# A change to a kernel

A Trainium2 kernel in raw Bass. Each change is traced through the code before it is run; then its result is given, and at the end why.

## The inputs

From the reference program:

~~~python
kernel_name = 'mk_gnn_ffn_d4_gnn_r8_32a928'
~~~

The reference program's inputs, by name, type and shape:

~~~text
x: float32 [256, 768]
src: int32 [4096]
dst: int32 [4096]
edge_type_3: int32 [4096]
L0_gnn_query_embs: float32 [8, 64, 768]
L0_gnn_W_rel1: float32 [3, 768, 768]
L0_gnn_W_root1: float32 [768, 768]
L0_gnn_b1: float32 [768]
L0_gnn_W_rel2: float32 [3, 768, 768]
L0_gnn_W_root2: float32 [768, 768]
L0_gnn_b2: float32 [768]
L0_gnn_Wg: float32 [768, 1536]
L0_gnn_bg: float32 [768]
L0_gnn_Wq: float32 [768, 1536]
L0_gnn_bq: float32 [768]
L0_ffn_g1: float32 [768]
L0_ffn_b1: float32 [768]
L0_ffn_g2: float32 [768]
L0_ffn_b2: float32 [768]
L0_ffn_Wr: float32 [768]
L0_ffn_br: float32 []
L0_ffn_Wq: float32 [768, 768]
L0_ffn_bq: float32 [768]
L0_ffn_Wk: float32 [768, 768]
L0_ffn_bk: float32 [768]
L0_ffn_Wv: float32 [768, 768]
L0_ffn_bv: float32 [768]
L0_ffn_Wo: float32 [768, 768]
L0_ffn_bo: float32 [768]
L0_ffn_Wm: float32 [768, 768]
L0_ffn_bm: float32 [768]
L0_ffn_W1: float32 [768, 384]
L0_ffn_bf1: float32 [384]
L0_ffn_W2: float32 [384, 768]
L0_ffn_bf2: float32 [768]
L1_gnn_W1: float32 [768, 1024]
L1_gnn_a_src1: float32 [4, 256]
L1_gnn_a_dst1: float32 [4, 256]
L1_gnn_b1: float32 [1024]
L1_gnn_g1: float32 [1024]
L1_gnn_be1: float32 [1024]
L1_gnn_Wr1: float32 [768, 1024]
L1_gnn_br1: float32 [1024]
L1_gnn_W2: float32 [1024, 768]
L1_gnn_a_src2: float32 [1, 768]
L1_gnn_a_dst2: float32 [1, 768]
L1_gnn_b2: float32 [768]
L1_gnn_g2: float32 [768]
L1_gnn_be2: float32 [768]
L1_gnn_Wr2: float32 [1024, 768]
L1_gnn_br2: float32 [768]
L1_ffn_Wr: float32 [8, 768]
L1_ffn_Wi: float32 [8, 384, 768]
L1_ffn_bi: float32 [8, 384]
L1_ffn_Wo: float32 [8, 768, 384]
L1_ffn_bo: float32 [8, 768]
L2_gnn_W1: float32 [1024, 768]
L2_gnn_att_src1: float32 [8, 128]
L2_gnn_att_dst1: float32 [8, 128]
L2_gnn_b1: float32 [1024]
L2_gnn_W2: float32 [768, 1024]
L2_gnn_att_src2: float32 [1, 768]
L2_gnn_att_dst2: float32 [1, 768]
L2_gnn_b2: float32 [768]
L2_ffn_gate_w: float32 [8, 768]
L2_ffn_gate_b: float32 [8]
L2_ffn_W1: float32 [8, 768, 768]
L2_ffn_B1: float32 [8, 768]
L2_ffn_W3: float32 [8, 768, 768]
L2_ffn_B3: float32 [8, 768]
L2_ffn_W2: float32 [8, 384, 768]
L2_ffn_B2: float32 [8, 768]
L2_ffn_Ws1: float32 [768, 768]
L2_ffn_Bs1: float32 [768]
L2_ffn_Ws3: float32 [768, 768]
L2_ffn_Bs3: float32 [768]
L2_ffn_Ws2: float32 [384, 768]
L2_ffn_Bs2: float32 [768]
L3_gnn_W: float32 [64, 64]
L3_gnn_attn_l: float32 [1, 12, 64]
L3_gnn_attn_r: float32 [1, 12, 64]
L3_gnn_W_res: float32 [64, 64]
L3_ffn_W_qkv: float32 [2304, 768]
L3_ffn_b_qkv: float32 [2304]
L3_ffn_W_gate: float32 [8, 768]
L3_ffn_b_gate: float32 [8]
L3_ffn_A: float32 [8, 16, 768]
L3_ffn_B_lora: float32 [8, 2304, 16]
L3_ffn_W_proj: float32 [768, 768]
L3_ffn_b_proj: float32 [768]
~~~

## The kernel

This version passes the check below. Parts that the changes do not touch are left out, as marked.

~~~python
from contextlib import ExitStack
import concourse.bass as bass
from concourse import mybir
P = 128
F32 = mybir.dt.float32
BF16 = mybir.dt.bfloat16
FR = mybir.dt.float32r
I32 = mybir.dt.int32
I16 = mybir.dt.int16
ALU = mybir.AluOpType
ACT = mybir.ActivationFunctionType
AX = mybir.AxisListType
N = 256
D = 768
# ... lines 15 to 22 left out
WARM = (7, 8, 8, 8, 8)
# ... lines 24 to 44 left out
def _plan():
    def rgcn(n):
        return [[("root" + n, "Wroot" + n, None, 6, "V")] + [("rel" + n + str(r), "Wrel" + n, r, 6, "V") for r in range(3)],
                [("gh" + n, "Wgh", None, 6, "V")],
# ... lines 49 to 62 stand in the diff
            main.append(("f2c" + str(e - 1), "f2W2", e - 1, 3, "V"))
        main.append(("f2b" + str(e), *(("f2W3", e) if e < 8 else ("f2Ws3", None)), 6, "V"))
    main.append(("f2c7", "f2W2", 7, 3, "V"))
    main.append(("f2c8", "f2Ws2", None, 3, "V"))
# ... lines 67 to 73 left out
        for label, name, index, n, low in part:
# ... lines 75 to 86 left out
TILES, UNITS, FIRST, CLOSER = _plan()
class Sem:
    def __init__(self, handle, step=1):
        self.handle, self.step, self.count, self.point = handle, step, 0, {}
# ... lines 91 to 93 left out
    def also(self, *name):
        if name:
            assert self.point.get(name, self.count) == self.count, name
            self.point[name] = self.count
        return self.handle, self.step
# ... lines 99 to 109 left out
    def wait_ge(self, sem, *name):
        assert name or sem is self.own
        if isinstance(self.e, Tally):
            return
        value = sem.point[name] if name else sem.count
        if value > self.seen.get(id(sem), 0):
            self.e.wait_ge(sem.handle, value)
            self.seen[id(sem)] = value
def build(nc, dr, out, qgr):
    ctx = ExitStack()
    with ctx:
# ... lines 121 to 131 left out
        X = sb("X", 1536)
        XN = sb("XN", 1536)
# ... lines 134 to 142 left out
        with nc.sbuf_tensor("pad", [P, 8192], F32), nc.sbuf_tensor("AS", [P, 3072], FR) as AS, \
                nc.sbuf_tensor("XS", [P, 3072], FR) as XS, nc.sbuf_tensor("GS", [P, 3072], FR) as GS:
# ... lines 145 to 150 left out
        pe, act, vec, pool = newsem("pe_done"), newsem("act_done"), newsem("vec_done"), newsem("pool_done")
# ... lines 152 to 154 left out
        x_in, cols_in, edges_in, query_in, lora_in, stored = (newsem(n, 16) for n in (
# ... lines 156 to 161 left out
        T, A, V, G, L = Port(pe), Port(act), Port(vec), Port(pool), Port()
        x3 = X[:, :].rearrange("p (m f) -> p m f", m=2)
        xn3 = XN[:, :].rearrange("p (m f) -> p m f", m=2)
        XT = XTt[:, :].rearrange("p (k n) -> p k n", k=KT)
        AhT = AhTt[:, :].rearrange("p (r k n) -> p r k n", r=3, k=2)
        L3, L13 = (t[:, :].rearrange("p (m s) -> p m s", m=2) for t in (LOGS, LOGS1))
        ASv, XSv, GSv = (v[:, :].rearrange("p (a k n) -> p a k n", a=2, k=6) for v in (AS, XS, GS))
        HSv = HS[:, :].rearrange("p (a k n) -> p a k n", a=2, k=8)
        GH = [GS[:, 1536 * i:1536 * (i + 1)].rearrange("p (a k n) -> p a k n", a=2, k=3) for i in range(2)]
        def col(name, i=0, n=None):
            a, w = COLS[name]
            return cp[:, a + i:a + i + (w - i if n is None else n)]
# ... lines 174 to 177 left out
        def sm(name, n):
            if name not in smalls:
                at = sum(k for _, k in smalls.values())
                assert at + n <= 2560
                smalls[name] = (at, n)
            at, k = smalls[name]
            assert k == n, name
            return SM[:, at:at + n]
        def sm2(name, n):
            return sm(name, 2 * n).rearrange("p (m e) -> p m e", m=2)
# ... lines 188 to 200 left out
        def bank_at(i, name, *free):
            for sem, *point in held.get(i, ()):
                T.wait_ge(sem, *point)
            held[i] = free
            bank_of[name] = i
            return banks[i]
# ... lines 207 to 209 left out
        def ps(*name):
            return banks[bank_of[name]]
# ... lines 212 to 214 left out
        def w_hi(i, n=1):
            return WH[:, TILES[i].pair * TILE:(TILES[i].pair + n) * TILE]
        def w_lo(i, n=1):
            return WL[:, TILES[i].pair * TILE:(TILES[i].pair + n) * TILE]
        def low(i):
            return lo if TILES[i].low == "V" else log
        def ahead(i):
            return min(TILES[i].end, i + NPAIR)
        def feed_act(upto):
            for i in range(A.fed, upto):
                t = TILES[i]
                A.wait_ge(landed[t.unit % NRAW], t.unit)
                if t.owner is not None:
                    A.wait_ge(pe, "w", t.owner)
                A.e.activation(w_hi(i), w_raw(i), ACT.Copy).then_inc(*hi("w", i))
            A.fed = max(A.fed, upto)
        def feed_vec(upto):
            for i in range(V.fed, upto):
                if TILES[i].low == "V":
                    V.wait_ge(hi, "w", i)
                    V.e.tensor_tensor(w_lo(i), w_raw(i), w_hi(i), ALU.subtract).then_inc(*lo("w", i))
            V.fed = max(V.fed, upto)
        def feed_pool(upto):
            for i in range(G.fed, upto):
                if TILES[i].low == "G":
                    G.wait_ge(hi, "w", i)
                    G.e.tensor_tensor(w_lo(i), w_raw(i), w_hi(i), ALU.subtract).then_inc(*log("w", i))
            G.fed = max(G.fed, upto)
        def load_units(upto):
            for u in range(L.fed, len(UNITS)):
# ... lines 245 to 247 left out
                src = dr[name] if index is None else dr[name][index]
# ... lines 249 to 259 left out
        def load_row(name, width, free=None, parts=None):
# ... lines 261 to 272 left out
        def three_N(wh, wl, x):
            return [(x[0], wh), (x[0], wl), (x[1], wh)]
        def mm(o, pairs, first=True, last=True, lint=False):
            n = len(pairs)
            for i, (l, r) in enumerate(pairs):
                ins = T.e.matmul(o, l, r, start=i == 0 and first, stop=i == n - 1 and last, skip_group_check=lint)
            return ins
        def tr(o, i):
            n = i.shape[0]
            return T.e.transpose(o, i, ident[0:n, 0:n])
        def xs_at(k):
            return XSv[:, 0, k, :], XSv[:, 1, k, :]
        def gs_at(k):
            return GSv[:, 0, k, :], GSv[:, 1, k, :]
        def gh_at(i):
            return lambda k: (GH[i][:, 0, k, :], GH[i][:, 1, k, :])
        def pe_gemm_T(name, t0, f0, f1, xs, free, before=None, more=None, at_=None):
            for f in range(f0, f1):
                b = bank((name, f), free(f)) if at_ is None else bank_at(at_[f % len(at_)], (name, f), free(f))
                T.wait_ge(low(t0 + f), "w", t0 + f)
                wh, wl = w_hi(t0 + f), w_lo(t0 + f)
# ... lines 294 to 302 left out
        def pe_gemm_N(name, t0, kt, nn, xs, free, before=None, more=None, wide=512, c0=0):
            i = t0
            hold = {}
            for c in range(c0, c0 + nn, 256):
                n = 2 if kt == 6 else 1
                h = c % wide
                for m in range(2):
                    if h == 0:
                        hold[m] = bank((name, c, m), free(c, m))
                    T.wait_ge(low(i + n - 1), "w", i + n - 1)
                    o = hold[m][:, h:h + 256]
                    ms = slice(m * P, (m + 1) * P)
                    for k in range(kt):
                        if before is not None and c == 0 and m == 0:
                            before(k)
                        if kt == 6:
                            wh, wl = (v.rearrange("p (t k c) -> p t k c", t=2, k=6)[:, :, k, :]
                                      for v in (w_hi(i, 2), w_lo(i, 2)))
                        else:
                            wh, wl = (v.rearrange("p (k c) -> p k c", k=kt)[:, k, :] for v in (w_hi(i), w_lo(i)))
                        x = xs(k)
                        ins = mm(o, three_N(wh, wl, (x[0][:, ms], x[1][:, ms])), k == 0, k == kt - 1 and more is None)
                    if more is not None:
                        ins = mm(o, more(m, c, c + 256), False, True)
                    ins.then_inc(*pe(name, c, m))
                for j in range(i, i + n):
                    pe.also("w", j)
                i += n
        def pe_lin8(name, t0, us, free, before, at_, between=None):
            for u in us:
                bs = [bank_at(at_[u][m], (name, u, m), free(u, m)) for m in range(2)]
                for k in range(8):
# ... lines 335 to 337 left out
                    T.wait_ge(low(i), "w", i)
                    if u == us[0]:
                        before(k)
                    wh, wl = w_hi(i)[:, j * 256:(j + 1) * 256], w_lo(i)[:, j * 256:(j + 1) * 256]
                    for m in range(2):
                        ms = slice(m * P, (m + 1) * P)
                        ins = mm(bs[m][:, 0:256], three_N(wh, wl, (HSv[:, 0, k, ms], HSv[:, 1, k, ms])), k == 0, k == 7)
                        if k == 7:
                            ins.then_inc(*pe(name, u, m))
                            if m and j == 2:
# ... lines 348 to 353 stand in the diff
            else:
                bs = [bank_at(at_[j], (name, 2 * j), *free(2 * j)) for j in range(kt // 2)]
            for m in range(2):
                before(m)
                for k in range(kt):
                    h = (k % 2) * 256
                    ins = tr(bs[k // 2][:, h + m * P:h + (m + 1) * P], src[:, m, k * P:(k + 1) * P])
                    if m and k % 2:
                        ins.then_inc(*pe(name, k - 1))
        def warm(name, n):
            b = bank(("warm", name), (pe, "warm", name))
            T.wait_ge(cols_in, "cols")
            for _ in range(n):
                ins = T.e.matmul(b[:, 0:256], ident, iota[:, 0:256], start=True, stop=True)
            ins.then_inc(*pe("warm", name))
        def two(b):
            return b[:, :].rearrange("p (k n) -> p k n", k=2)
        def fetch(name, f):
            A.wait_ge(vec, "tiny")
            A.e.activation(sm("fetch" + name, 1), sm("tiny", 1), f).then_inc(*act())
# ... lines 374 to 377 left out
        def act_upper(h, src, *name):
            A.e.activation(h, src, ACT.Copy).then_inc(*act("upper", *name))
        def vec_lower(l, src, h, *name):
            V.wait_ge(act, "upper", *name)
            V.e.tensor_tensor(l, src, h, ALU.subtract).then_inc(*vec("lower", *name))
        def act_gemm(t0, n, evac=None, f0=0):
# ... lines 384 to 388 left out
        def vec_gemm(t0, n, evac=None, f0=0):
# ... lines 390 to 394 left out
        def act_gemm_N(name, t0, kt, nn, evac=None):
            for j, c in enumerate(range(0, nn, 256)):
                feed_act(ahead(t0 + j * (2 if kt == 6 else 1)))
                if evac is not None and (c % 512 or c + 256 >= nn):
                    for m in range(2):
                        evac(name, m, c - c % 512, c + 256)
        def vec_gemm_N(name, t0, kt, nn, evac):
            for j, c in enumerate(range(0, nn, 256)):
                feed_vec(ahead(t0 + j * (2 if kt == 6 else 1)))
                if c % 512 or c + 256 >= nn:
                    for m in range(2):
                        evac(name, m, c - c % 512, c + 256)
        def part(name, c0, c1, m):
            return bank_of[name, c0, m], (name, c1 - 256, m)
        def n_out(name, c0, c1, m):
            return banks[bank_of[name, c0, m]][:, 0:c1 - c0]
        def vec_stats(name, src, F, before):
            half = F // 2
            for m in range(2):
                before(m)
                for c in range(2):
                    V.e.bn_stats(sm((name, "st", m), 12)[:, 6 * c:6 * c + 6],
                                 src[:, m, c * half:(c + 1) * half]).then_inc(*vec())
        def xstat(name, m, c0, c1):
            V.wait_ge(vec)
            for c in range(c0 // 256, c1 // 256):
                V.e.bn_stats(sm((name, "st", m), 18)[:, 6 * c:6 * c + 6], x3[:, m, 256 * c:256 * (c + 1)]).then_inc(*vec())
        def vec_moments(name, n):
            ag, rs = sm2((name, "ag"), 2), sm((name, "rs"), 2)
            V.wait_ge(vec)
            for m in range(2):
                V.e.bn_aggr(ag[:, m, :], sm((name, "st", m), n)).then_inc(*vec(name, "moments", m))
            V.wait_ge(act, name, "sqrt")
            V.e.reciprocal(rs, rs).then_inc(*vec())
            V.wait_ge(vec)
        def act_sqrt(name, then=None):
            fetch(name, ACT.Sqrt)
            A.wait_ge(vec, name, "moments", 1)
            A.wait_ge(cols_in, "cols")
            A.e.activation(sm((name, "rs"), 2), sm2((name, "ag"), 2)[:, :, 1], ACT.Sqrt,
                           bias=col("eps")).then_inc(*act(name, "sqrt"))
            if then is not None:
                fetch(name + "then", then)
        def vec_norm(name, src, dst, F):
            ag, rs = sm2((name, "ag"), 2), sm((name, "rs"), 2)
            for m in range(2):
                V.e.tensor_scalar(dst[:, m, 0:F], src[:, m, 0:F], ag[:, m, 0:1], rs[:, m:m + 1],
                                  ALU.subtract, ALU.mult).then_inc(*vec(name, m))
        def vec_ln(name, src, dst, F, stats=None):
            if stats is not None:
# ... lines 445 to 450 stand in the diff
        dcode = wk(16832, a=32)
        NB = 10
        oh = [wk(at, a=512).bitcast(BF16) for at in (*range(3072, 6144, 512), *range(14592, 16640, 512))]
# ... lines 454 to 463 left out
        def adj_sync():
# ... lines 465 to 469 left out
            L.e.dma_start(x3, dr["x"].rearrange("(m p) f -> p m f", p=P)).then_inc(*x_in("x"))
            L.e.dma_start(XN[:, 0:1024], dr["pick"]).then_inc(*pick_in("pick"))
            L.e.dma_start(cp[:, :], dr["cols"]).then_inc(*cols_in("cols"))
# ... lines 473 to 481 left out
        def adj_pe():
# ... lines 483 to 496 left out
            def queries(c, i0):
# ... lines 498 to 500 left out
                wh, wl = (v.rearrange("p (t k c) -> p t k c", t=2, k=6) for v in (w_hi(i, 2), w_lo(i, 2)))
                for k in range(6):
                    T.wait_ge(vec, "lower", "q", k)
                    for m in range(4):
                        ms = slice(m * P, (m + 1) * P)
# ... lines 506 to 634 left out
        def rgcn_pe(n):
# ... lines 636 to 644 left out
            def products(t0, bs, first, last, at, before):
                for f in range(6):
                    o = bs[f // 2][:, (f % 2) * 256:(f % 2) * 256 + 256]
                    T.wait_ge(low(t0 + f), "w", t0 + f)
                    wh, wl = w_hi(t0 + f), w_lo(t0 + f)
# ... lines 650 to 675 left out
        def rgcn_act(n):
            t0 = FIRST["root" + n]
            def x_in_(k):
                src = XT if n == "1" else hT
# ... lines 680 to 689 left out
                act_upper(pair_of(AG_IN[r], 0, f), two(ps("ag" + n, r, f)), "ag" + n, r, f)
# ... lines 691 to 708 left out
            for f in range(6):
# ... lines 710 to 715 left out
                A.e.activation(hT[:, f, :], ps("hid" + n, f // 2)[:, (f % 2) * 256:(f % 2) * 256 + 256], ACT.Relu,
                               bias=col("g0b" + n, f, 1)).then_inc(*act("hid" + n, f))
# ... lines 718 to 720 left out
        def rgcn_vec(n):
            t0 = FIRST["root" + n]
            def x_in_(k):
                src = XT if n == "1" else hT
                vec_lower(pair_of(XSv, 1, k), src[:, k:k + 2, :], pair_of(XSv, 0, k), "x" + n, k)
            def aggregate(r, f):
                vec_lower(pair_of(AG_IN[r], 1, f), two(ps("ag" + n, r, f)), pair_of(AG_IN[r], 0, f), "ag" + n, r, f)
# ... lines 728 to 748 left out
        def gate_sync(n):
            last, nxt = FIRST["gh" + n], FIRST["root2" if n == "1" else "f0q"]
            def before(b):
                return (n, b - 2) if b >= 2 else ("1", b + 6) if n == "2" else None
# ... lines 753 to 1195 left out
        fq, fk, fv, fom, fw1 = (FIRST["f0" + n] for n in ("q", "k", "v", "om", "w1"))
# ... lines 1197 to 1203 left out
        def l0ffn_pe():
# ... lines 1205 to 1242 left out
            for c in range(0, 768, 256):
# ... lines 1244 to 1246 left out
                for part_ in range(2):
# ... lines 1248 to 1250 left out
                    wh, wl = (v.rearrange("p (t k c) -> p t k c", t=2, k=6) for v in (w_hi(i, 2), w_lo(i, 2)))
                    for m in range(2):
                        o = ob[m][:, h:h + 256]
                        ms = slice(m * P, (m + 1) * P)
# ... lines 1255 to 1260 left out
                        if part_ == 0:
                            T.wait_ge(*row_sem("f0bom"))
                            T.wait_ge(vec, "mT")
                            ins = mm(o, [(mT[0:2, ms], row("f0bom")[0:2, c:c + 256])], False, False, True)
                        ins.then_inc(*pe("om", c, part_, m))
                    for j in (i, i + 1):
                        pe.also("w", j)
                    i += 2
            warm("f0c", WARM[2])
# ... lines 1270 to 1277 stand in the diff
                if after is not None:
                    A.wait_ge(*after)
                for i in range(2):
                    A.e.activation(nT[:, k + i, :], two(ps(name, k))[:, i, :], ACT.Identity, bias=col(be, k + i, 1),
                                   scale=col(g, k + i, 1)).then_inc(*act())
                act.also(name, k)
# ... lines 1284 to 1289 left out
        def affine_vec(name, g, be, after=None):
# ... lines 1291 to 1293 left out
            for i in range(2):
                V.e.tensor_scalar(nT[:, 2 + i, :], two(ps(name, 2))[:, i, :], col(g, 2 + i, 1), col(be, 2 + i, 1),
                                  ALU.mult, ALU.add).then_inc(*vec())
# ... lines 1297 to 1299 left out
        def l0ffn_act():
# ... lines 1301 to 1303 left out
            A.wait_ge(vec, "f0a", "moments", 1)
            A.wait_ge(vec, "tiny")
            A.e.activation(sm(("f0b", "rs"), 2), sm2(("f0a", "ag"), 2)[:, :, 1], ACT.Sqrt,
                           bias=sm("eps2", 1), scale=1.00001).then_inc(*act("f0b", "sqrt"))
            A.e.activation(sm(("f0a", "rs"), 2), sm2(("f0a", "ag"), 2)[:, :, 1], ACT.Sqrt,
                           bias=col("eps")).then_inc(*act("f0a", "sqrt"))
# ... lines 1310 to 1312 left out
            A.e.activation(srow, ps("z0")[:, 0:256], ACT.Sigmoid, bias=col("f0br")).then_inc(*act("srow"))
            A.wait_ge(vec, "f0bq8")
            act_gemm(fq, 6, lambda f: A.e.activation(f0qA[:, f, :], ps("f0q", f)[:, 0:256], ACT.Identity,
                                                     bias=sm("f0bq8", 6)[:, f:f + 1], scale=-0.125).then_inc(*act("f0q", f)))
            act_gemm(fk, 6, lambda f: A.e.activation(f0kA[:, f, :], ps("f0k", f)[:, 0:256], ACT.Identity,
                                                     bias=col("f0bk", f, 1)).then_inc(*act("f0k", f)))
# ... lines 1319 to 1323 left out
            def beside(i):
                if i == 2:
                    A.wait_ge(pool, "mix")
                    act_upper(GSv[:, 0, :, :], mixT, "mix")
            pair_act(att0, beside)
            for c in range(0, 12, 2):
                feed_act(ahead(fom + c))
            act_sqrt("f0c", ACT.Gelu)
            affine_act("nT1", "f0g2", "f0b2", (pe, "om", 512, 1, 1))
            def gelu(k):
                A.e.activation(gtmp[:, k, :], ps("f0u", k)[:, 0:256], ACT.Gelu, bias=col("f0bf1", k, 1)).then_inc(*act("gelu", "f0", k))
# ... lines 1335 to 1341 stand in the diff
            V.wait_ge(vec)
            for m in range(2):
                V.e.bn_aggr(ag[:, m, :], sm(("f0a", "st", m), 18)).then_inc(*vec("f0a", "moments", m))
            V.wait_ge(act, "f0b", "sqrt")
            V.e.reciprocal(twice, twice).then_inc(*vec())
            V.wait_ge(vec)
            for m in range(2):
                V.e.tensor_scalar(HN[:, m, :], x3[:, m, :], ag[:, m, 0:1], twice[:, m:m + 1],
                                  ALU.subtract, ALU.mult).then_inc(*vec("f0b", m))
            V.wait_ge(act, "f0a", "sqrt")
            V.e.reciprocal(once, once).then_inc(*vec())
            V.wait_ge(vec)
            affine_vec("nT0", "f0g1", "f0b1")
            for m in range(2):
                V.e.tensor_scalar(xn3[:, m, :], x3[:, m, :], ag[:, m, 0:1], once[:, m:m + 1],
                                  ALU.subtract, ALU.mult).then_inc(*vec("f0a", m))
            V.wait_ge(cols_in, "cols")
            V.e.tensor_scalar(sm("f0bq8", 6), col("f0bq"), -0.125, None, ALU.mult).then_inc(*vec("f0bq8"))
# ... lines 1360 to 1368 left out
            V.e.reciprocal(ssum, ssum).then_inc(*vec())
# ... lines 1370 to 1377 left out
            V.e.tensor_scalar(pooled, pooled, ssum, None, ALU.mult).then_inc(*vec("pooled"))
# ... lines 1379 to 1398 left out
            for k in range(6):
                V.wait_ge(vec, "pooled")
                V.e.scalar_tensor_tensor(out=mixT[:, k, :], in0=srow, scalar=pooled[:, k:k + 1], in1=nT[:, k, :],
                                         op0=ALU.mult, op1=ALU.add).then_inc(*vec("mixT", k))
# ... lines 1403 to 1420 left out
            for c in range(0, 768, 256):
                feed_vec(ahead(fom + c // 256 * 4))
                feed_vec(ahead(fom + c // 256 * 4 + 2))
                if c:
                    c0 = c - c % 512
                    for m in range(2):
                        V.wait_ge(pe, "om", c, 1, m)
                        V.wait_ge(pool, "lower", "mix")
                        V.e.tensor_tensor(hx[:, m, c0:c + 256], ps("om", c0, m)[:, 0:c + 256 - c0], xn3[:, m, c0:c + 256],
                                          ALU.add).then_inc(*vec("hx", c0, m))
            vec_ln("f0c", hx, xn3, D, lambda m: V.wait_ge(vec, "hx", 512, m))
            affine_vec("nT1", "f0g2", "f0b2", (pe, "om", 512, 1, 1))
            for k in range(3):
                feed_vec(ahead(fw1 + k))
                vec_lower(GH[0][:, 1, k, :], gtmp[:, k, :], GH[0][:, 0, k, :], "gelu", "f0", k)
            V.wait_ge(*row_sem("f0bf2"))
# ... lines 1437 to 1449 stand in the diff
            G.wait_ge(vec, "mrow")
            G.e.tensor_tensor(mixT, mixT, mrow.unsqueeze(1).broadcast_to((P, 6, 256)), ALU.mult).then_inc(*pool("mix"))
            G.wait_ge(act, "upper", "mix")
            G.e.tensor_tensor(GSv[:, 1, :, :], mixT, GSv[:, 0, :, :], ALU.subtract).then_inc(*pool("lower", "mix"))
# ... lines 1454 to 1554 left out
        def gat_vec(g, evac, at=nothing):
# ... lines 1556 to 1597 left out
        def xl_dots(g, name, m, c, rows_, count):
            V.wait_ge(pe, name, c, m)
            for h in range(c // g.C, (c + 256) // g.C):
                dots(g, ps(name, c, m)[:, h * g.C - c:(h + 1) * g.C - c], m, h, rows_, count)
            vec.also(name + "dots", c, m)
# ... lines 1603 to 1674 left out
        def xs_pe(name):
            pe_to_T(name + "T", xn3, KT, lambda m: T.wait_ge(vec, name, m), lambda k: [(vec, "lower", name, k)])
        def xs_act(name):
            for k in range(0, 6, 2):
                A.wait_ge(pe, name + "T", k)
                act_upper(pair_of(XSv, 0, k), two(ps(name + "T", k)), name, k)
        def xs_vec(name):
            for k in range(0, 6, 2):
                V.wait_ge(pe, name + "T", k)
                vec_lower(pair_of(XSv, 1, k), two(ps(name + "T", k)), pair_of(XSv, 0, k), name, k)
        def xt_pool(name):
            for k in range(0, 6, 2):
                G.wait_ge(vec, "lower", name, k)
                G.e.tensor_tensor(XT[:, k:k + 2, :], pair_of(XSv, 0, k), pair_of(XSv, 1, k), ALU.add).then_inc(*pool(name + "T", k))
        w1, wr1, w2, wr2 = (FIRST["g1" + n] for n in ("W1", "Wr1", "W2", "Wr2"))
        g1xl = wk(0, m=2, f=1024)
# ... lines 1691 to 1707 left out
            load_row("g1ad2", 768, (vec, "g1a_rows"))
            load_units(wr2 + 8)
            load_row("g1b2", 768, (vec, "g1a_o", 1, 2))
            load_row("g1g2", 768, (vec, "g1b_rows"))
# ... lines 1712 to 1722 stand in the diff
                if i in (-1, 0, 2, 4):
                    skip(*{-1: (0, 1), 0: (1, 3), 2: (3, 4), 4: (4, 5)}[i])
            gat_pe(gat1, lambda o, h: as_rows(gat1, o, h), lambda: T.wait_ge(act, "g1xl", 768, 1), at)
            skip(5, 7)
# ... lines 1727 to 1749 left out
        def xl_act(name, t0, xl):
            feed_act(ahead(t0))
            for c in range(0, 768, 256):
                feed_act(ahead(t0 + c // 128 + 2))
                xl_out(name, xl, c)
        def xl_out(name, xl, c):
            for m in range(2):
                A.wait_ge(vec, name + "dots", c, m)
                act_copy(xl[:, m, c:c + 256], ps(name, c, m)[:, 0:256], name, c, m)
# ... lines 1759 to 1768 stand in the diff
            vec.also(g.name + "dots")
        def xm_act(name, t0, xl):
            for u in range(3):
                lin8_feed(feed_act, t0, [u])
                if u < 2:
                    xm_out(name, xl, u)
        def xm_out(name, xl, u):
            for m in range(2):
# ... lines 1777 to 1784 stand in the diff
                act_gemm(wr1, f1, lambda f: A.e.activation(
                    rT[:, f, :], ps("g1r", f)[:, 0:256], ACT.Identity, bias=col("g1br1", f, 1)).then_inc(*act("g1r", f)), f0)
            def at(i):
                if i == -1:
                    xl_out("g1xl", g1xl, 768)
# ... lines 1790 to 1794 left out
            for k in range(0, 8, 2):
                A.wait_ge(pe, "h1T", k)
                for i in range(2):
                    A.e.activation(h1T[:, k + i, :], two(ps("h1T", k))[:, i, :], ACT.Relu, bias=col("g1be1", k + i, 1),
                                   scale=col("g1g1", k + i, 1)).then_inc(*act())
                act.also("h1", k)
            skip(7, 8)
            for k in range(0, 8, 2):
                A.wait_ge(vec, "h1sum", k)
                act_upper(HSv[:, 0, k:k + 2, :], h1T[:, k:k + 2, :], "h1", k)
            xm_act("g1xm", w2, g1xl2)
            fetch("g1exp2", ACT.Exp)
            one_act(gat1b, "g1xm", g1xl2)
            lin8_feed(feed_act, wr2, [0])
# ... lines 1809 to 1816 stand in the diff
            def at(i):
                if i in (0, 1, 2, 4, 5):
                    skip(*{0: (0, 2), 1: (2, 3), 2: (3, 4), 4: (4, 5), 5: (5, 6)}[i])
            add = scale_add(g1o, lambda m, c: row("g1b1")[:, c], 256, lambda: V.wait_ge(*row_sem("g1b1")))
# ... lines 1821 to 1835 left out
            count = []
# ... lines 1837 to 1859 left out
            ag, rr = sm2(("g1l2", "ag"), 2), sm(("g1l2", "rs"), 2)
            V.wait_ge(*row_sem("g1g2"))
            for m in range(2):
                V.e.scalar_tensor_tensor(out=g1o2[:, m, :], in0=g1o2[:, m, :], scalar=ag[:, m, 0:1],
                                         in1=row("g1g2")[:, 0:768], op0=ALU.subtract, op1=ALU.mult).then_inc(*vec("g1g2", m))
            V.wait_ge(vec)
            for m in range(2):
                V.e.scalar_tensor_tensor(out=x3[:, m, :], in0=g1o2[:, m, :], scalar=rr[:, m:m + 1], in1=x3[:, m, :],
                                         op0=ALU.mult, op1=ALU.add).then_inc(*vec("g1x", m))
            lin8_feed(feed_vec, wr2, [1])
            for m in range(2):
                xstat("f1a", m, 0, 256)
            skip_out(1)
# ... lines 1873 to 1882 stand in the diff
                pool.also("g1rows" if n == "g1be2" else n)
        def logits_pe(name, wname, tname):
            b = bank((name,), (vec, name + "raw"))
            wvw = col(wname).rearrange("p (k e) -> p k e", k=6)
            T.wait_ge(pool, tname + "T", 4)
            for m in range(2):
                ins = mm(b[:, 8 * m:8 * m + 8], [(XT[:, k, m * P:(m + 1) * P], wvw[:, k, :]) for k in range(6)])
# ... lines 1890 to 1892 left out
        def top2_rank(name, val, n, m):
# ... lines 1894 to 1901 left out
            V.e.tensor_tensor(q[:, m, :, :], q[:, m, :, :], lt8[:, 0:n, 0:n], ALU.mult).then_inc(*vec())
# ... lines 1903 to 1944 left out
        def bias_pe(name, n, width):
            T.wait_ge(vec, name + "cT")
            T.wait_ge(*row_sem(width))
            for m in range(2):
                for c0, c1 in ((0, 512), (512, 768)):
                    b = bank((name + "b", m, c0), (vec, name + "b", m, c0))
                    mm(b[:, 0:c1 - c0], [(XN[0:n, m * P:(m + 1) * P], row(width)[0:n, c0:c1])]).then_inc(
# ... lines 1952 to 1962 left out
        def split_pe(e):
            return lambda k: T.wait_ge(vec, "lower", "gelu", e, k)
        def f1up(e):
            return FIRST["f1up" + str(e)]
        def f1dn(e):
            return FIRST["f1dn" + str(e)]
# ... lines 1969 to 1972 left out
        def l1ffn_pe():
            warm("f1a", WARM[4])
            xs_pe("f1a")
            def down(e):
                pe_gemm_N(("f1d", e), f1dn(e), 3, 768, gh_at(e % 2), lambda c, m: (vec, "f1d", e, c, m), split_pe(e))
# ... lines 1978 to 1983 left out
            down(0)
            comb_pe("f1", lg, 8)
            up(2, 0, 3)
            bias_pe("f1", 8, "f1bo")
            down(1)
# ... lines 1989 to 1995 stand in the diff
            for e in range(8):
                def gelu(k):
                    if e:
                        A.wait_ge(vec, "lower", "gelu", e - 1, k)
                    A.e.activation(gtmp[:, k, :], ps(("f1u", e), k)[:, 0:256], ACT.Gelu,
                                   bias=col("f1bi", e * 3 + k, 1)).then_inc(*act("gelu", e, k))
                    if e >= 2:
                        A.wait_ge(pe, ("f1d", e - 2), 512, 1)
                    A.wait_ge(act)
                    act_upper(GH[e % 2][:, 0, k, :], gtmp[:, k, :], "gelu", e, k)
                act_gemm(f1up(e), 3, gelu)
                if e == 1:
# ... lines 2008 to 2014 stand in the diff
            def down(e):
                def out_(name, m, c0, c1):
                    xv = x3[:, m, c0:c1]
                    V.wait_ge(pe, name, c1 - 256, m)
                    if e:
# ... lines 2020 to 2028 stand in the diff
                    V.e.tensor_copy(lg, logits("f1z")).then_inc(*vec("f1zraw"))
                    top2_rank("f1", lg, 8, 0)
                elif part_ == 1:
# ... lines 2032 to 2034 left out
                else:
                    V.wait_ge(act, "f1exp")
                    V.e.tensor_tensor(lg, lg, sm2("f1sel", 8), ALU.mult).then_inc(*vec())
                    vec_norm8("f1", lg)
                    vec.also("f1comb")
            for e in range(8):
                if e == 2:
                    comb_vec("f1", 8)
                for k in range(3):
# ... lines 2044 to 2046 left out
                    vec_lower(GH[e % 2][:, 1, k, :], gtmp[:, k, :], GH[e % 2][:, 0, k, :], "gelu", e, k)
                if e == 1:
                    route(2)
                if e == 2:
                    bias_vec("f1", "f1d")
                if e:
                    down(e - 1)
# ... lines 2054 to 2059 stand in the diff
        g2xl2 = wk(0, m=2, f=768)
        gat2 = Gat("g2a_", 8, 128, g2xl, 6144, L3, (4, 5, 6, 7))
        gat2b = Gat("g2b_", 1, 768, g2xl2, 6144, L3, None)
        def l2gnn_sync():
            load_units(v1 + 10)
# ... lines 2065 to 2071 left out
        def h2_turn(k0, i):
            bs = [bank_at(i + j, ("h2T", k0 + 2 * j), (vec, "lower", "h2", k0 + 2 * j)) for j in range(2)]
            for m in range(2):
                T.wait_ge(vec, "g2a_o", m, k0)
                for k in range(4):
                    h = (k % 2) * 256
                    ins = tr(bs[k // 2][:, h + m * P:h + (m + 1) * P], g2o[:, m, (k0 + k) * P:(k0 + k + 1) * P])
# ... lines 2079 to 2089 stand in the diff
            gat_pe(gat2, lambda o, h: as_rows(gat2, o, h), lambda: T.wait_ge(act, "g2xl", 768, 1), at)
            def between(u, k):
                if (u, k) == (0, 4):
                    h2_turn(4, 2)
# ... lines 2094 to 2096 left out
            one_turn(gat2b, 1, 2)
            T.wait_ge(act, "g2xm", 2, 1)
            one_agg(gat2b, 0, (4, 5))
# ... lines 2100 to 2107 stand in the diff
                if i == -1:
                    xl_out("g2xl", g2xl, 768)
            gat_act(gat2, at)
            for k in range(0, 8, 2):
                A.wait_ge(pe, "h2T", k)
                A.e.activation(HSv[:, 0, k:k + 2, :], two(ps("h2T", k)), ACT.Relu).then_inc(*act("h2", k))
            xm_act("g2xm", v2, g2xl2)
# ... lines 2115 to 2122 stand in the diff
                V.wait_ge(act, "h2", k)
                V.e.scalar_tensor_tensor(out=HSv[:, 1, k:k + 2, :], in0=two(ps("h2T", k)), scalar=0.0,
                                         in1=HSv[:, 0, k:k + 2, :], op0=ALU.max, op1=ALU.subtract).then_inc(*vec("lower", "h2", k))
            def at(i):
# ... lines 2127 to 2132 left out
            count = []
            for u in range(3):
# ... lines 2135 to 2137 left out
                if u == 1:
                    V.wait_ge(*row_sem("g2b2"))
                    V.e.tensor_tensor(x3, x3, bcast2("g2b2"), ALU.add).then_inc(*vec("g2x"))
            one_vec(gat2b)
            add = scale_add(x3, lambda m, c: x3[:, m, c], 768, lambda: V.wait_ge(vec, "g2x"))
# ... lines 2143 to 2157 left out
        def l2ffn_pe():
            warm("f2a", WARM[4])
            xs_pe("f2a")
            def down(e):
                pe_gemm_N(("f2d", e), f2("c", e), 3, 768, gh_at(e % 2), lambda c, m: (vec, "f2d", e, c, m),
                          lambda k: T.wait_ge(vec, "lower", "f2g", e, k))
# ... lines 2164 to 2177 left out
        def l2ffn_act():
            act_sqrt("f2a")
            xs_act("f2a")
            for e in range(9):
                i = e % 2
                def first(f):
# ... lines 2184 to 2186 left out
                    A.e.activation(hb[i][:, f, :], ps(("f2a", e), f)[:, 0:256], ACT.Identity,
                                   bias=b1).then_inc(*act("f2h", e, f))
# ... lines 2189 to 2207 left out
        def l2ffn_vec():
            vec_ln("f2a", x3, xn3, D)
            xs_vec("f2a")
            def down(e):
                def out_(name, m, c0, c1):
                    xv = x3[:, m, c0:c1]
                    V.wait_ge(pe, name, c1 - 256, m)
                    if e:
                        V.wait_ge(vec, *(("f2d", e - 1, c0, m) if e > 1 else ("f2b", m, c0)))
                    if e < 8:
                        V.e.scalar_tensor_tensor(out=xv, in0=n_out(name, c0, c1, m), scalar=comb9[:, m, e:e + 1], in1=xv,
                                                 op0=ALU.mult, op1=ALU.add).then_inc(*vec("f2d", e, c0, m))
                    else:
                        V.e.tensor_tensor(xv, xv, n_out(name, c0, c1, m), ALU.add).then_inc(*vec("f2d", e, c0, m))
                        xstat("g3a", m, c0, c1)
                vec_gemm_N(("f2d", e), f2("c", e), 3, 768, out_)
# ... lines 2224 to 2359 left out
        def l3gnn_vec():
# ... lines 2361 to 2374 left out
            def out_(m, h0, h1, c0, c1, p, den):
                n = h1 - h0
                V.e.tensor_tensor(g3o[:, m, h0 * 64:h1 * 64].rearrange("p (h c) -> p h c", h=n),
                                  p.rearrange("p (h c) -> p h c", h=n),
                                  den[:, h0:h1].unsqueeze(2).broadcast_to((P, n, 64)), ALU.mult).then_inc(*vec())
# ... lines 2380 to 2404 left out
        def l3ffn_pe():
# ... lines 2406 to 2408 left out
            def q_base(f):
# ... lines 2410 to 2413 left out
                wh, wl = w_hi(zq + f), w_lo(zq + f)
# ... lines 2415 to 2452 left out
        def l3ffn_act():
# ... lines 2454 to 2462 left out
            for f in range(6):
                A.e.activation(f3qA[:, f, :], ps("f3q", f // 2)[:, (f % 2) * 256:(f % 2) * 256 + 256], ACT.Identity,
                               bias=sm("f3bq8", 6)[:, f:f + 1], scale=-0.125).then_inc(*act("f3q", f))
            act_gemm(zk, 6, lambda f: A.e.activation(f3kA[:, f, :], ps("f3k", f)[:, 0:256], ACT.Identity,
                                                     bias=col("f3bk", f, 1)).then_inc(*act("f3k", f)))
# ... lines 2468 to 2702 left out
def kernel(**inputs):
# ... lines 2704 to 2707 left out
    dr = {k: nc.dram_tensor(k + "_in", v.shape, mybir.dt.from_np(v.dtype), kind="ExternalInput").ap()
# ... lines 2709 to 2714 left out
~~~

## The check

Each version is built for the chip and then run in the instruction-level simulator with its race detector on. The run must end, and the outputs must be finite and agree with the reference within bounds. A version can fail by a data race, a semaphore race, a deadlock, NaN or inf, wrong values, a read of memory that it has not written, or a refusal by the build. The simulator fills memory that was never written with NaN and refuses most reads of bytes that still belong to an earlier tile.

## Change 1, to the kernel above

~~~diff
--- before.py
+++ after.py
@@ -49,14 +49,14 @@
                 [("qh" + n, "Wqh", None, 6, "V"), ("qq" + n, "Wqq", None, 6, "GGGGVV")]]
     main = [("f0q", "f0Wq", None, 6, "V"), ("f0k", "f0Wk", None, 6, "V"), ("f0v", "f0Wv", None, 6, "V"),
             ("f0om", "f0Wom", None, 12, "V"), ("f0w1", "f0W12", None, 6, "V"),
-            ("g1W1", "g1W1", None, 8, "V"), ("g1Wr1", "g1Wr1", None, 8, "V"),
+            ("g1W1", "g1W1", None, 8, "VVGGVVVV"), ("g1Wr1", "g1Wr1", None, 8, "V"),
             ("g1W2", "g1W2", None, 8, "V"), ("g1Wr2", "g1Wr2", None, 8, "V")]
     for e in range(8):
         main.append(("f1up" + str(e), "f1Wi", e, 3, "V"))
         if e:
             main.append(("f1dn" + str(e - 1), "f1Wo", e - 1, 3, "V"))
     main.append(("f1dn7", "f1Wo", 7, 3, "V"))
-    main += [("g2W1", "g2W1", None, 8, "V"), ("g2W2", "g2W2", None, 8, "V")]
+    main += [("g2W1", "g2W1", None, 8, "VVGGVVVV"), ("g2W2", "g2W2", None, 8, "V")]
     for e in range(9):
         main.append(("f2a" + str(e), *(("f2W1", e) if e < 8 else ("f2Ws1", None)), 6, "V"))
         if 0 < e < 8:
@@ -348,6 +348,73 @@
                                 pe.also("w", i)
                         elif m and j == 2:
                             ins.then_inc(*pe("w", i))
+        def pe_halves(name, t0, xs, free, before, ln, at_):
+            for m in range(2):
+                ms = slice(m * P, (m + 1) * P)
+                for c in range(0, 768, 256):
+                    if m and c == 512:
+                        half_turn(ln, 0, at_)
+                    if c % 512 == 0:
+                        b = bank_at(2 * m + c // 512, (name, c, m), free(c, m))
+                    i = t0 + c // 256
+                    T.wait_ge(low(i), "w", i)
+                    wh, wl = (v.rearrange("p (k c) -> p k c", k=3) for v in (w_hi(i), w_lo(i)))
+                    for k in range(3):
+                        if m == 0 and c == 0:
+                            before(k)
+                        x = xs(k)
+                        ins = mm(b[:, c % 512:c % 512 + 256], three_N(wh[:, k, :], wl[:, k, :], (x[0][:, ms], x[1][:, ms])),
+                                 k == 0, k == 2)
+                    ins.then_inc(*pe(name, c, m))
+                    if m:
+                        pe.also("w", i)
+        def halves_act(ln, t0):
+            feed_act(t0 + 4)
+            fetch(ln, ACT.Sqrt)
+            half_sqrt(ln, 0)
+            feed_act(t0 + 6)
+            for k in range(0, 6, 2):
+                half_upper(ln, 0, k)
+            feed_act(t0 + 7)
+            half_sqrt(ln, 1)
+            for k in range(0, 6, 2):
+                half_upper(ln, 1, k)
+        def halves_vec(ln, t0, evac):
+            feed_vec(t0 + 4)
+            for c0, c1 in ((0, 512), (512, 768)):
+                evac(0, c0, c1)
+                xstat(ln, 0, c0, c1)
+            half_ln(ln, 0)
+            half_norm(ln, 0, x3)
+            feed_vec(t0 + 6)
+            evac(1, 0, 512)
+            for k in range(0, 6, 2):
+                half_lower(ln, 0, k)
+            xstat(ln, 1, 0, 512)
+            evac(1, 512, 768)
+            xstat(ln, 1, 512, 768)
+            half_ln(ln, 1)
+            half_norm(ln, 1, x3)
+            for k in range(0, 6, 2):
+                half_lower(ln, 1, k)
+        XL_AT = {(0, 0): 4, (256, 0): 5, (0, 1): 2, (256, 1): 3, (512, 0): 0, (512, 1): 1, (768, 0): 6, (768, 1): 7}
+        def pe_xl(name, t0, ln):
+            for c, m in XL_AT:
+                i = t0 + c // 128
+                b = bank_at(XL_AT[c, m], (name, c, m), (act, name, c, m))
+                T.wait_ge(low(i + 1), "w", i + 1)
+                wh, wl = (v.rearrange("p (t k c) -> p t k c", t=2, k=6) for v in (w_hi(i, 2), w_lo(i, 2)))
+                ms = slice(m * P, (m + 1) * P)
+                for k in range(6):
+                    if (c, m, k) == (256, 0, 3):
+                        half_turn(ln, 1, (7, 0, 1))
+                    T.wait_ge(vec, "lower", ln, m, k - k % 2)
+                    x = xs_at(k)
+                    ins = mm(b[:, 0:256], three_N(wh[:, :, k, :], wl[:, :, k, :], (x[0][:, ms], x[1][:, ms])), k == 0, k == 5)
+                ins.then_inc(*pe(name, c, m))
+                if m:
+                    for j in (i, i + 1):
+                        pe.also("w", j)
         def pe_to_T(name, src, kt, before, free, at_=None):
             if at_ is None:
                 bs = [bank((name, 2 * j), *free(2 * j)) for j in range(kt // 2)]
@@ -445,6 +512,41 @@
                 vec_stats(name, src, F, stats)
             vec_moments(name, 12 if stats is not None else 18)
             vec_norm(name, src, dst, F)
+        def half_ln(name, m, n=18):
+            V.wait_ge(vec)
+            V.e.bn_aggr(sm2((name, "ag"), 2)[:, m, :], sm((name, "st", m), n)).then_inc(*vec(name, "moments", m))
+        def half_sqrt(name, m):
+            A.wait_ge(vec, name, "moments", m)
+            A.wait_ge(cols_in, "cols")
+            A.e.activation(sm((name, "rs"), 2)[:, m:m + 1], sm2((name, "ag"), 2)[:, m, 1:2], ACT.Sqrt,
+                           bias=col("eps")).then_inc(*act(name, "sqrt", m))
+        def half_norm(name, m, src):
+            ag, rs = sm2((name, "ag"), 2), sm((name, "rs"), 2)
+            V.wait_ge(act, name, "sqrt", m)
+            V.e.reciprocal(rs[:, m:m + 1], rs[:, m:m + 1]).then_inc(*vec())
+            V.wait_ge(vec)
+            for i, (c0, c1) in enumerate(((0, 256), (256, D))):
+                V.e.tensor_scalar(xn3[:, m, c0:c1], src[:, m, c0:c1], ag[:, m, 0:1], rs[:, m:m + 1],
+                                  ALU.subtract, ALU.mult).then_inc(*vec(name, m, i))
+        def half_turn(name, m, at_):
+            for k in range(0, 6, 2):
+                b = bank_at(at_[k // 2], (name + "T", m, k), (vec, "lower", name, m, k))
+                if k < 4:
+                    T.wait_ge(vec, name, m, k // 2)
+                for j in range(2):
+                    ins = tr(b[:, j * P:(j + 1) * P], xn3[:, m, (k + j) * P:(k + j + 1) * P])
+                ins.then_inc(*pe(name + "T", m, k))
+        def half_of_x(name, m, k):
+            return ps(name + "T", m, k)[:, 0:256].rearrange("p (k n) -> p k n", k=2)
+        def half_upper(name, m, k):
+            A.wait_ge(pe, name + "T", m, k)
+            act_upper(XSv[:, 0, k:k + 2, m * P:(m + 1) * P], half_of_x(name, m, k), name, m, k)
+        def half_lower(name, m, k):
+            V.wait_ge(pe, name + "T", m, k)
+            vec_lower(XSv[:, 1, k:k + 2, m * P:(m + 1) * P], half_of_x(name, m, k),
+                      XSv[:, 0, k:k + 2, m * P:(m + 1) * P], name, m, k)
+            if m:
+                vec.also("lower", name, k)
         ei = wk(16640, a=96).bitcast(I32)
         io16 = wk(16896, a=384).bitcast(I16)
         ef = wk(16736, a=96)
@@ -1270,8 +1372,8 @@
             pe_to_T("nT1", xn3, KT, lambda m: T.wait_ge(vec, "f0c", m), lambda k: [(vec if k == 2 else act, "nT1", k)])
             pe_gemm_T("f0u", fw1, 0, 3, xs_at, lambda f: (act, "gelu", "f0", f),
                       lambda k: T.wait_ge(vec, "lower", "nT1", k - k % 2))
-            pe_gemm_N("f0d", fw1 + 3, 3, 768, gh_at(0), lambda c, m: (vec, "f0d", c - c % 512, m),
-                      lambda k: T.wait_ge(vec, "lower", "gelu", "f0", k))
+            pe_halves("f0d", fw1 + 3, gh_at(0), lambda c, m: (vec, "f0d", c, m),
+                      lambda k: T.wait_ge(vec, "lower", "gelu", "f0", k), "g1a", (4, 5, 6))
         def affine_act(name, g, be, after=None):
             for k in (0, 4):
                 A.wait_ge(pe, name, k)
@@ -1335,7 +1437,7 @@
                 A.wait_ge(act)
                 act_upper(GH[0][:, 0, k, :], gtmp[:, k, :], "gelu", "f0", k)
             act_gemm(fw1, 3, gelu)
-            act_gemm_N("f0d", fw1 + 3, 3, 768)
+            halves_act("g1a", fw1 + 3)
         def l0ffn_vec():
             feed_vec(fq + NPAIR - 1)
             ag, once, twice = sm2(("f0a", "ag"), 2), sm(("f0a", "rs"), 2), sm(("f0b", "rs"), 2)
@@ -1437,13 +1539,12 @@
             V.e.tensor_tensor(x3, x3, hx, ALU.add).then_inc(*vec())
             V.wait_ge(vec)
             V.e.tensor_tensor(x3, x3, bcast2("f0bf2"), ALU.add).then_inc(*vec("f0x"))
-            def down(name, m, c0, c1):
-                V.wait_ge(pe, name, c1 - 256, m)
+            def down(m, c0, c1):
+                V.wait_ge(pe, "f0d", c1 - 256, m)
                 V.wait_ge(vec, "f0x")
-                V.e.tensor_tensor(x3[:, m, c0:c1], x3[:, m, c0:c1], n_out(name, c0, c1, m),
+                V.e.tensor_tensor(x3[:, m, c0:c1], x3[:, m, c0:c1], n_out("f0d", c0, c1, m),
                                   ALU.add).then_inc(*vec("f0d", c0, m))
-                xstat("g1a", m, c0, c1)
-            vec_gemm_N("f0d", fw1 + 3, 3, 768, down)
+            halves_vec("g1a", fw1 + 3, down)
         def l0ffn_pool():
             G.wait_ge(vec, "f0v", 512, 1)
             G.wait_ge(vec, "mixT", 5)
@@ -1712,11 +1813,8 @@
         def hs_before(name):
             return lambda k: T.wait_ge(vec, "lower", name, k - k % 2)
         def l1gnn_pe():
-            warm("g1a", WARM[4])
-            xs_pe("g1a")
+            pe_xl("g1xl", w1, "g1a")
             turn[0] = 0
-            pe_gemm_N("g1xl", w1, 6, 1024, xs_at, lambda c, m: (act, "g1xl", c, m),
-                      lambda k: T.wait_ge(vec, "lower", "g1a", k - k % 2), wide=256)
             def skip(f0, f1):
                 pe_gemm_T("g1r", wr1, f0, f1, xs_at, lambda f: (act, "g1r", f), at_=(6, 7) if f0 else (3,))
             def at(i):
@@ -1759,10 +1857,9 @@
         def xl_vec(g, name, t0, rows_):
             count = []
             feed_vec(ahead(t0))
-            for c in range(0, 1024, 256):
-                for m in range(2):
-                    xl_dots(g, name, m, c, rows_, count)
-                if c < 768:
+            for c, m in XL_AT:
+                xl_dots(g, name, m, c, rows_, count)
+                if m and c < 768:
                     feed_vec(ahead(t0 + c // 128 + 2))
             V.wait_ge(vec)
             vec.also(g.name + "rows")
@@ -1777,8 +1874,6 @@
                 A.wait_ge(vec, name + "dots", u, m)
                 act_copy(xl[:, m, u * 256:(u + 1) * 256], ps(name, u, m)[:, 0:256], name, u, m)
         def l1gnn_act():
-            act_sqrt("g1a")
-            xs_act("g1a")
             xl_act("g1xl", w1, g1xl)
             fetch("g1exp", ACT.Exp)
             def skip(f0, f1):
@@ -1809,8 +1904,6 @@
             act_sqrt("g1l2")
             lin8_feed(feed_act, wr2, [1, 2])
         def l1gnn_vec():
-            vec_ln("g1a", x3, xn3, D)
-            xs_vec("g1a")
             xl_vec(gat1, "g1xl", w1, ("g1as1", "g1ad1"))
             def skip(f0, f1):
                 vec_gemm(wr1, f1, None, f0)
@@ -1873,10 +1966,11 @@
             lin8_feed(feed_vec, wr2, [2])
             skip_out(2)
         def l1gnn_pool():
+            feed_pool(w1 + 4)
             for n in ("g1br2", "g1be2"):
                 G.wait_ge(*row_sem(n))
                 for m in range(2):
-                    G.wait_ge(vec, "g1a", m)
+                    G.wait_ge(vec, "g1a", m, 1)
                     if n == "g1be2":
                         G.wait_ge(pool, "g1br2", m)
                     G.e.tensor_tensor(x3[:, m, :], x3[:, m, :], row(n)[:, 0:768], ALU.add).then_inc(*pool(n, m))
@@ -1989,7 +2083,7 @@
             for e in range(3, 8):
                 up(e, 0, 3)
                 down(e - 1)
-            down(7)
+            pe_halves(("f1d", 7), f1dn(7), gh_at(1), lambda c, m: (vec, "f1d", 7, c, m), split_pe(7), "g2a", (4, 5, 6))
         def l1ffn_act():
             act_sqrt("f1a", ACT.Gelu)
             xs_act("f1a")
@@ -2008,7 +2102,7 @@
                     act_softmax8("f1", lg)
                 if e:
                     act_gemm_N(None, f1dn(e - 1), 3, 768)
-            act_gemm_N(None, f1dn(7), 3, 768)
+            halves_act("g2a", f1dn(7))
         def l1ffn_vec():
             vec_ln("f1a", x3, xn3, D)
             xs_vec("f1a")
@@ -2020,9 +2114,10 @@
                         V.wait_ge(vec, *(("f1d", e - 1, c0, m) if e > 1 else ("f1b", m, c0)))
                     V.e.scalar_tensor_tensor(out=xv, in0=n_out(name, c0, c1, m), scalar=lg[:, m, e:e + 1], in1=xv,
                                              op0=ALU.mult, op1=ALU.add).then_inc(*vec("f1d", e, c0, m))
-                    if e == 7:
-                        xstat("g2a", m, c0, c1)
-                vec_gemm_N(("f1d", e), f1dn(e), 3, 768, out_)
+                if e < 7:
+                    vec_gemm_N(("f1d", e), f1dn(e), 3, 768, out_)
+                else:
+                    halves_vec("g2a", f1dn(7), lambda m, c0, c1: out_(("f1d", 7), m, c0, c1))
             def route(part_):
                 if part_ == 0:
                     V.wait_ge(pe, "f1z")
@@ -2054,6 +2149,7 @@
             down(7)
         def l1ffn_pool():
             xt_pool("f1a")
+            feed_pool(FIRST["g2W1"] + 4)
         v1, v2 = FIRST["g2W1"], FIRST["g2W2"]
         g2xl = wk(0, m=2, f=1024)
         g2o = wk(2048, m=2, f=1024)
@@ -2079,11 +2175,8 @@
                     if m and k % 2:
                         ins.then_inc(*pe("h2T", k0 + k - 1))
         def l2gnn_pe():
-            warm("g2a", WARM[4])
-            xs_pe("g2a")
+            pe_xl("g2xl", v1, "g2a")
             turn[0] = 0
-            pe_gemm_N("g2xl", v1, 6, 1024, xs_at, lambda c, m: (act, "g2xl", c, m),
-                      lambda k: T.wait_ge(vec, "lower", "g2a", k - k % 2), wide=256)
             def at(i):
                 if i == 9:
                     h2_turn(0, 0)
@@ -2100,8 +2193,6 @@
             one_agg(gat2b, 1, (6, 7))
             turn[0] = 0
         def l2gnn_act():
-            act_sqrt("g2a")
-            xs_act("g2a")
             xl_act("g2xl", v1, g2xl)
             fetch("g2exp", ACT.Exp)
             def at(i):
@@ -2115,8 +2206,6 @@
             fetch("g2exp2", ACT.Exp)
             one_act(gat2b, "g2xm", g2xl2)
         def l2gnn_vec():
-            vec_ln("g2a", x3, xn3, D)
-            xs_vec("g2a")
             xl_vec(gat2, "g2xl", v1, ("g2as1", "g2ad1"))
             def h2_lower(k):
                 V.wait_ge(pe, "h2T", k)
~~~

### Trace

1. The diff, hunk by hunk:
 - `_plan`: `g1W1` and `g2W1` get low string `"VVGGVVVV"`, so tiles 2 and 3 have their low part made on Pool (`log`).
 - New `pe_halves`: PSUM banks 0 to 3, turn banks from `at_`. `halves_act` and `halves_vec` are its partners. `pe_xl` uses `XL_AT` banks 4,5,2,3,0,1,6,7.
 - New `half_ln`, `half_sqrt`, `half_norm`, `half_turn`, `half_upper`, `half_lower`: SM columns, XN, XS, names with `m`.
 - `l0ffn` (PE, ACT, DVE): `f0d` goes through halves and `g1a` normalisation moves there.
 - `l1gnn`: warm, `xs_*`, `act_sqrt` and `vec_ln` removed, `pe_xl` added, `xl_vec` reordered. Pool gains `feed_pool(w1 + 4)` and waits `(vec, "g1a", m, 1)`.
 - `l1ffn`/`l2gnn`: the same for `("f1d", 7)` and `g2a`, with `feed_pool(FIRST["g2W1"] + 4)`.

2. Tile indices. `f0w1` has 6 tiles, so `fw1 + 3` is t0 and w1 = t0+3. `f1dn7` has 3, followed directly by `g2W1`, so v1 = t0+3 again. Pool tiles are t0+5 and t0+6. `pe_xl` waits `low(i + 1)` for pairs (0,1) V, (2,3) G, (4,5) V, (6,7) V. Every pair has one maker, and that maker's later count covers the first tile.

3. Does Pool write WL while the PE still reads it? `feed_pool` waits `hi("w", i)`, and ACT made that tile only after `A.wait_ge(pe, "w", t.owner)`. The slot is free by then. Three SBUF operands are legal on Pool. How `load_units` waits before reusing a raw buffer is left out. A low string of `"GGGGVV"` already passes, so mixed makers are known to that code, though the unit size is not shown.

4. `pe_halves`, m=0: c=0 takes `bank_at(0, ("f0d",0,0))`, c=256 writes the other half of bank 0, c=512 takes bank 1. With m=1 these are banks 2 and 3. Starting the group at c=256 clears the bank's bits but leaves data, and the c=0 group is finished, so its sums stay. DVE's `evac(0, 0, 512)` waits `(pe, "f0d", 256, 0)`, after both writes. The free points `(vec, "f0d", 0|512, m)` match `vec("f0d", c0, m)`. For `("f1d", 7)` the free is `(vec, "f1d", 7, c, m)` and `out_` gives `vec("f1d", e, c0, m)`, with e=7 in that call. Names agree.

5. Weight slots and deadlock. NPAIR is left out; take an owner four tiles back, which the constants suggest. `feed_act(t0 + 4)` makes t0+3, owner t0-1: finished before halves. `feed_act(t0 + 6)` needs "w" of t0 and t0+1, given at m=1, c=0 and c=256, both before `half_turn(ln, 0, at_)`. `half_turn` at m=1, c=512 needs `vec(ln,0,0|1)`, which needs `half_sqrt(ln,0)`, issued before that feed. `feed_act(t0 + 7)` needs t0+2, given at m=1, c=512, while ACT has only the m=0 uppers to finish first; those need turns already issued. No cycle.

6. DVE side: `feed_vec(t0 + 6)` needs hi of t0+4, from ACT's second feed, needing m=1, c=0 only. `evac(1, 0, 512)` needs `(256, 1)`, before the turn. Then `half_lower(ln, 0, k)` waits PE turn and ACT upper, and `evac(1, 512, 768)` waits c=512. Acyclic.

7. `half_turn` data: k=0 waits part 0 (columns 0:256, transposing 0:256). k=2 waits part 1 (256:768), and k=4 reads 512:768, covered by the same part. Every read column is normalised first.

8. Statistics: `xstat` begins with `V.wait_ge(vec)`, so x3 from the add is complete. `half_ln` waits again before `bn_aggr` of all 18 columns (c=0,1,2). `half_norm` waits the sqrt, inverts one column, waits, reads. ACT's sqrt of m=1 touches `rs[:, 1:2]`, disjoint from m=0. The Trainium skill says a DVE read-after-write needs a semaphore; each pair here has one.

9. `pe_xl`, first trips. (0,0): bank 4, free `(vec,"lower",ln,0,0)`. (256,0): bank 5, and at k=3 `half_turn(ln, 1, (7, 0, 1))` interrupts an open group. Could it clear bank 5's bits? The zero region is a bank, and 7, 0, 1 are others; bits in 5 persist. Banks 0 and 1 are held by `f0d` m=0, evacuated. That turn needs the m=1 norm, which depends on `f0d` (512,1) and `half_sqrt(ln,1)`, not on the open group.

10. Does (256,0) starve for `log` w1+3? ACT makes w1+3 at `feed_act(t0 + 7)` and Pool runs `feed_pool(w1 + 4)` first in `l1gnn_pool`, before its `g1a` waits. In `l1ffn_pool` it follows `xt_pool`. Nothing circular.

11. Middle and last trips. (0,1) bank 2 and (256,1) bank 3 wait the evacuated `f0d` m=1. (512,0) bank 0 waits `lower` (1,2) and `lo` of w1+5. `xl_act` feeds w1+4,5 after pe "w" w1, from (0,1). DVE issues dots in `XL_AT` order and feeds after (0,1): same order as PE. (768,0) and (768,1) take banks 6 and 7, freed by lowers (0,4) and (1,0). `xl_out` waits dots per `(c, m)`, so ACT and DVE reads of one bank are ordered. The later `at_=(3,)` finds (256,1) held with `(act, "g1xl", 256, 1)`, supplied in `xl_act`.

12. Overwrites. XN is rewritten after `(pe, "f0d", 256, 0)`, later on PE than the nT1 transposes; for `f1` later than `bias_pe`. XS is rewritten after the turn on PE, past `f0u` or `f1up7`. Pool's `xt_pool` reads of XS are ordered through `logits_pe`, which waits `"T", 4`. XS m=0 columns are read while m=1 columns are written: disjoint slices.

13. Removed blocks: `V.wait_ge(act, name, "sqrt")` is replaced per m. Pool's WAR on x3 is now `(vec, "g1a", m, 1)`, the last read of that half; `evac` then writes only m=1. `fetch(ln, ACT.Sqrt)` keeps the SM name. `bank_of["g1aT", 1, k]` is set in `l1gnn_pe` yet used in `l0ffn_act`; this needs PE's whole stream traced before ACT's. The driver lines are left out, so no fault can be rested on it.

14. Weighing: no printed line gives a race, cycle or missing producer. The riskiest access is the turn inside the open group of bank 5, closed by banks 7, 0, 1 and their held points. Unseen remain raw-buffer release and trace order. The forecast is a pass.

Verdict before the run: it passes the check (chance of passing: 81 in 100).

### Result

The version passed the check. It also gave the right result on a Trainium2 chip.

## Why change 1 passed

A near version deadlocked:

~~~text
DeadlockException: Deadlock detected!
simulate(): machine quiescent with 59 timeline(s) still parked — deadlock:
  core 0 I-10510: parked on SemWait { wait: SyncWait { sync_type: semaphore, id: 102, ant_name: Some("vec_done"), wait_mode: sem_ge_imm, wait_value: Some(497), wait_reg: None }, receive_overhead_ns: 29 }
  core 0 I-105
~~~

From that version to this one:

~~~diff
--- before.py
+++ after.py
@@ -374,9 +374,8 @@
             half_sqrt(ln, 0)
             feed_act(t0 + 6)
-            for k in (0, 2):
+            for k in range(0, 6, 2):
                 half_upper(ln, 0, k)
             feed_act(t0 + 7)
             half_sqrt(ln, 1)
-            half_upper(ln, 0, 4)
             for k in range(0, 6, 2):
                 half_upper(ln, 1, k)
~~~

The easiest place to break is the handshake between ACT and DVE in `halves_act` and `halves_vec`. In `halves_vec`, all three `half_lower(ln, 0, k)` stand before `evac(1, 512, 768)`, the last `xstat` and `half_ln(ln, 1)`. Each `half_lower` waits for `act` "upper" of its k. `half_ln(ln, 1)` makes `(name, "moments", 1)`, on which `half_sqrt(ln, 1)` waits.

ACT must therefore issue all three m=0 uppers before `half_sqrt(ln, 1)`. The line `for k in range(0, 6, 2):` ahead of that call does so. These uppers need only the PE turn of m=0. That turn needs the m=0 norm, whose sqrt ACT issued earlier.

The near version issued only k = 0 and 2 first and put `half_upper(ln, 0, 4)` after `half_sqrt(ln, 1)`. DVE then waits for upper (0, 4), ACT waits for moments 1, and each stands behind the other in program order. The message shows I-10510 parked on `vec_done` at 497. The message does not name the instruction's engine. The parked timelines likely follow from DVE and ACT waiting on each other.

The deciding rule comes from the code: a wait needs a producer not queued behind that wait. The skill pages add that the ScalarE and VectorE queues are strict FIFO.

The trace in hindsight. The forecast was right. Steps 5 and 6 decided it: step 5 has "ACT has only the m=0 uppers to finish first" before `feed_act(t0 + 7)`, and step 6 orders `half_lower` before `evac(1, 512, 768)`. Neither sets the uppers of m=0 against `half_sqrt(ln, 1)`, the edge the near version broke, so "Acyclic" was reached without it. Step 14 names the turn inside bank 5's open group as riskiest; its closure by banks 7, 0 and 1 holds. 

Step 5's four-tile owner distance was a guess, and steps 3 and 13 left raw-buffer release and trace order to unprinted lines. The pass settles these doubts for this version: it built, ended and gave right values, on the chip as well.

To carry over. When a stage is split into halves across two in-order engines, list both queues and check that every item the other engine awaits before producing the second half's input stands ahead of the wait for that input, down to the last k.
